# A change to a kernel

A Trainium2 kernel in raw Bass. Each change is traced through the code before it is run; then its result is given, and at the end why.

## The inputs

From the reference program:

~~~python
kernel_name = 'mk_audio_tower_d2_tok_audfeat256_r4_128345'
~~~

The reference program's inputs, by name, type and shape:

~~~text
x: float32 [8, 750, 64]
L0_tok_w_real: float32 [64, 64, 16]
L0_tok_w_imag: float32 [64, 64, 16]
L0_tok_phases: float32 [16]
L0_attn_Wk: float32 [64, 64]
L0_attn_bk: float32 [64]
L0_attn_Wq: float32 [64, 64]
L0_attn_bq: float32 [64]
L0_attn_Wv: float32 [64, 64]
L0_attn_bv: float32 [64]
L0_attn_Wr: float32 [64, 64]
L0_attn_br: float32 [64]
L0_ffn_w1s: float32 [255, 64]
L0_ffn_b1s: float32 [255]
L0_ffn_w2s: float32 [255, 64, 64]
L0_ffn_b2s: float32 [255, 64]
L1_attn_A_log: float32 [64, 16]
L1_attn_W_B: float32 [16, 64]
L1_attn_W_C: float32 [16, 64]
L1_attn_W_delta: float32 [64, 64]
L1_attn_b_delta: float32 [64]
L1_attn_D_param: float32 [64]
L1_ffn_router_w: float32 [8, 64]
L1_ffn_w1: float32 [8, 64, 64]
L1_ffn_b1: float32 [8, 64]
L1_ffn_w2: float32 [8, 64, 64]
L1_ffn_b2: float32 [8, 64]
~~~

## The kernel

This version passes the check below. Parts that the changes do not touch are left out, as marked.

~~~python
from contextlib import ExitStack
import numpy as np
import concourse.bass as bass
from concourse import mybir
F32 = mybir.dt.float32
BF16 = mybir.dt.bfloat16
I32 = mybir.dt.int32
ALU = mybir.AluOpType
ACT = mybir.ActivationFunctionType
AX = mybir.AxisListType.X
B, SIN, D = 8, 750, 64
TAPS = 16
S = SIN - TAPS + 1
J = 7
P = S // J
JA = 4
NA, NB = JA * P, (J - JA) * P
EPS = 1e-5
HEADS, DK = 8, 8
DEPTH = 8
NODES = 2 ** DEPTH - 1
INNER = 2 ** (DEPTH - 1) - 1
PRE = 32
SLOTS = 12
CH = SLOTS // 2
TILE = 128
NT = 78
ROW = 80
STATE = 16
EXPERTS = 8
BT = B * J
SW = S + 1
HALF = SW // 2
LANES = 16
assert (B * S + PRE * (TILE - 1)) // TILE <= NT
def after(step, times, names):
    return times * len(names) + names.index(step) + 1
def rounds(eng, body):
    for u in range(2):
        body(u, u, False)
    with eng.Fori(1, B // 2) as turn:
        for u in range(2):
            body(turn * 2 + u, u, True)
# ... lines 44 to 57 left out
def tiles(eng, seg, first, second=None):
    lo, hi = seg * SEGT, (seg + 1) * SEGT
    if second is None:
        first(lo, 0, seg > 0)
        first(lo + 1, 1, seg > 0)
        with eng.Fori(lo // 2 + 1, hi // 2) as turn:
            first(turn * 2, 0, True)
            first(turn * 2 + 1, 1, True)
        return
    first(lo, 0, seg > 0)
    first(lo + 1, 1, seg > 0)
    second(lo, 0, seg > 0)
    with eng.Fori(lo // 2 + 1, hi // 2) as turn:
        first(turn * 2, 0, True)
        second(turn * 2 - 1, 1, True)
        first(turn * 2 + 1, 1, True)
        second(turn * 2, 0, True)
    second(hi - 1, 1, True)
LN_VEC = ["sum", "mean", "centred", "square_sum", "normal"]
LN_ACT = ["square", "log", "rstd"]
# ... lines 78 to 81 left out
A3V = ["qt0", "qt1", "ctxm", "ksum", "krec", "mixn", "resid"]
A3A = ["et"]
T1P = ["xt", "st", "c0", "c1", "c2", "c3"]
SCP = ["xt", "z", "b0", "c0", "b1", "c1"]
SCA = ["xt0", "xt1", "z", "abs", "exp", "log", "b0", "c0", "b1", "c1"]
SCV = ["relu", "delta", "xd"]
FIV = ["skip", "h0", "h1"]
MOP = ["xt", "route", "ct"] + [f"{n}{g}" for g in range(4) for n in ("up", "rep")] + ["down"]
MOA = ["xt0", "xt1", "exp", "ct0", "ct1"] + [f"gelu{g}" for g in range(4)]
MOV = (["max", "sub", "sum", "rec", "prob", "top1", "eq1", "cand1", "first1", "hot1", "rest", "top2", "eq2", "cand2", "first2",
        "hot2", "both", "topsum", "guard", "guardrec", "kept", "comb"] + [f"gated{g}" for g in range(4)] + ["out"])
PREP_AT = {3: ["xt"], 6: ["z"], 15: ["b0", "c0", "b1", "c1"]}
CHUNKS = [(0, 2), (2, 4), (4, 6), (6, 7)]
T1A = ["xt0", "xt1", "s0", "s1", "s2", "s3"]
T1V = ["bit0", "bit1"] + [f"{n}{q}" for q in range(4) for n in ("pick", "hot")] + [f"lev{l}" for l in range(DEPTH)]
RK_ROWS = 37
RK_GROUPS = RK_ROWS + 4
SEG = 3
SEGT = NT // SEG
def program(nc, x, conv_r, conv_i, phase, att_k, att_qv, att_r, att_i, head_mask, ident, tree_1, tree_2, tree_b2,
            path, tri, tile_base, ssm_a, ssm_b, ssm_c, ssm_dt, ssm_bd, ssm_d, sel_d, sel_y,
            moe_r, moe_1, moe_2, moe_b2, sel_e, out):
    with ExitStack() as ctx:
        def sb(name, shape, dt=F32):
            return ctx.enter_context(nc.sbuf_tensor(name, shape, dt))
        def region(name, words):
            whole = sb(name, [128, words])
            def phase_buffers():
                at = [0]
                def take(shape, dt=F32):
                    n = int(np.prod(shape[1:]))
                    w = n if dt != BF16 else n // 2
                    ap = whole[0:shape[0], at[0]:at[0] + w]
                    at[0] += w
                    assert at[0] <= words, (name, at[0])
                    if dt != F32:
                        ap = ap.bitcast(dt)
                    if len(shape) == 3:
                        ap = ap.rearrange("p (a b) -> p a b", a=shape[1])
                    if len(shape) == 4:
                        ap = ap.rearrange("p (a b c) -> p a b c", a=shape[1], b=shape[2])
                    return ap
                return take
            return phase_buffers
        def sem(name):
            return ctx.enter_context(nc.semaphore(name))
        xi_dram = nc.dram_tensor("xi_dram", [B, S * D], F32, kind="Internal")
        sorted_dram = nc.dram_tensor("sorted_dram", [TILE * NT, ROW], F32, kind="Internal")
        y_dram = nc.dram_tensor("y_dram", [TILE * NT, D], F32, kind="Internal")
        ps = ctx.enter_context(nc.psum_tensor("ps", [128, 8, 512], F32))
# ... lines 132 to 140 left out
        front = region("front", 13900)
        take = front()
# ... lines 143 to 147 left out
        qsm = take([P, 2, BT]); qn = take([P, 2, J * D]); et = take([P, 2, J * D]); qt = take([D, 2, S])
        ctm = take([D, 2, D]); kr = take([D, 2, 2]); mixn = take([D, 2, D])
        take = front()
        rt = take([128, NT, ROW]); ys = take([128, NT, D])
        take = front()
        yg = take([P, BT, D])
        xe = take([65, 2, SW]); ct = take([EXPERTS, 2, SW]); gl = take([128, 2, SW])
        gs = take([128, 4, SW])
        mid = region("mid", 10600)
        take = mid()
        xt = take([65, 2, S]); bits = take([128, 2, S + 1], BF16)
        scr = take([P, 2, 2 * NODES]); pick = take([P, 2, J * NODES])
        take = mid()
        tot = take([P, PRE, BT + 1]); inc = take([P, PRE, BT + 1]); rank = take([P, BT, PRE]); gel = take([P, 2, BT, DEPTH])
        side = take([P, 6, BT]); cnt = take([P, 2, PRE]); cnti = take([P, PRE], I32); slf = take([P, 3, BT])
        cmp = take([1, NT, PRE]); pff = take([1, 2, NT])
        take = mid()
        zt = take([128, 2, 7 * 128]); zz = take([128, 2, 7 * 128])
        take = mid()
        asc = take([128, 8]); wb = take([128, 128]); wc = take([128, 128]); wdt = take([128, 128]); bdc = take([128, 1])
        dsc = take([128, 1]); seld = take([128, 8 * 128]); sely = take([128, 248])
        za = take([128, SW]); zb = take([128, SW]); zl = take([128, SW]); zr = take([128, SW]); yt = take([128, SW]); xp = take([P, J, 2, D])
        mor = take([D, EXPERTS]); mo1 = take([65, EXPERTS * D]); mo2 = take([128, 4 * D]); mob = take([EXPERTS, D])
        sele = take([EXPERTS, EXPERTS * D]); rankw = take([P, EXPERTS])
        small = [take([P, 2, J * EXPERTS]) for _ in range(12)]
        tiny = [take([P, 2, J]) for _ in range(10)]
        oo = take([P, 2, J * D])
        rear = region("rear", PRE * CH * D + PRE * D)
        take = rear()
        w2t = take([128, PRE * CH * D]); b2t = take([SLOTS, PRE * D])
        take = rear()
        xs = take([128, 2, SW]); dl = take([128, 2, SW]); xd = take([128, 2, SW]); brep = take([128, 2, SW]); crep = take([128, 2, SW])
        da = take([128, 2, SW]); xdb = take([128, 2, SW]); hs = take([128, 2, SW]); hc = take([128, 2, SW])
        block = ctx.enter_context(nc.Block())
        s_w = sem("weights_in"); s_cw = sem("conv_weights_in"); s_x = [sem("xw_in0"), sem("xw_in1")]
        s_ph = sem("phase_vec"); s_pha = sem("phase_act"); s_const = sem("constants_set")
        conv_done = sem("conv_done"); h_set = sem("h_set")
        ln_vec = [sem(f"ln{n}_vec") for n in range(4)]; ln_act = [sem(f"ln{n}_act") for n in range(4)]
        xi_out = [sem("xi_out0"), sem("xi_out1")]; xi_in = [sem("xi_in0"), sem("xi_in1")]
        a2p = sem("proj_pe"); a2v = sem("proj_vec"); a2a = sem("proj_act")
        a3p = sem("mix_pe"); a3v = sem("mix_vec"); a3a = sem("mix_act")
        s_sw = sem("scan_weights_in"); sset = sem("scan_const_set"); scp = sem("scan_prep_pe"); sca = sem("scan_prep_act"); scv = sem("scan_prep_vec")
        d_pe = sem("delta_spread"); x_pe = sem("xdelta_spread"); da_act = sem("decay"); xdb_vec = sem("drive"); scan_vec = sem("scanned")
        hc_pool = sem("read_out"); y_sum = sem("y_sum"); fiv = sem("scan_out_vec"); back_pe = sem("back_pe")
        mop = sem("expert_pe"); moa = sem("expert_act"); mov = sem("expert_vec"); hx_pool = sem("residual_pool"); row_out = [sem("row_out0"), sem("row_out1")]
        s_tw = sem("tree_weights_in"); row_set = sem("row_set"); tset = sem("tree_const_set")
        t1p = sem("score_pe"); t1a = sem("score_act"); t1v = sem("score_vec")
        rkv = sem("rank_vec"); rkp = sem("rank_pe"); rka = sem("rank_act")
# ... lines 196 to 199 left out
        def slot(b, u):
            return 8 * b + 16 - 8 * u
        def halves(ap):
            return ap.rearrange("p (n w) -> p n w", n=2)
        def v3(ap, j=J):
            return ap.rearrange("p (j d) -> p j d", j=j)
        @block.sync
        def _(sp):
# ... lines 208 to 210 left out
            def load_window(b, u, again):
                if again:
                    sp.wait_ge(conv_done, b - 1)
                sp.dma_start(xw[0:64, u, :], x[:, b, :]).then_inc(s_x[u], 16)
                sp.dma_start(xw[64:128, u, 0:SIN - 1], x[:, b, 1:SIN]).then_inc(s_x[u], 16)
            def store_xi(b, u, again):
                sp.wait_ge(ln_vec[0], after("normal", b, LN_VEC))
                sp.dma_start(xi_dram[b].rearrange("(p j d) -> p j d", p=P, j=J), xn[:, u, :, 0:D]).then_inc(xi_out[u], 16)
# ... lines 219 to 232 left out
            def load_xi(b, u, again):
                sp.wait_ge(xi_out[u], slot(b, u))
                if again:
                    sp.wait_ge(a3p, after("out", b - 2, A3P))
                sp.dma_start(xi[0:D, u, :], xi_dram[b].rearrange("(c s) -> c s", c=D)).then_inc(xi_in[u], 16)
            rounds(sp, load_xi)
            for n in range(SEG):
                sp.wait_ge(scattered, 16 * BT)
                sp.dma_start(rt[:, n * SEGT:(n + 1) * SEGT, :],
                             sorted_dram.ap().rearrange("(p g) w -> p g w", p=128)[:, n * SEGT:(n + 1) * SEGT, :]
                             ).then_inc(sorted_in[n], 16)
            for n in range(SEG):
                sp.wait_ge(y_act, (n + 1) * SEGT)
                sp.dma_start(y_dram.ap().rearrange("(p g) w -> p g w", p=128)[:, n * SEGT:(n + 1) * SEGT, :],
                             ys[:, n * SEGT:(n + 1) * SEGT, :]).then_inc(y_out, 16)
            sp.wait_ge(y_pe, NT)
            sp.wait_ge(z_act, NT)
            for dst, src in ((asc, ssm_a), (wb, ssm_b), (wc, ssm_c), (wdt, ssm_dt), (bdc, ssm_bd), (dsc, ssm_d), (seld, sel_d),
                             (sely, sel_y), (mor, moe_r), (mo1, moe_1), (mo2, moe_2), (mob, moe_b2), (sele, sel_e)):
                sp.dma_start(dst, src).then_inc(s_sw, 16)
            def store(b, u, again):
                sp.wait_ge(mov, after("out", b, MOV))
                sp.dma_start(out[b].rearrange("(p j) d -> p (j d)", j=J), oo[:, u, :]).then_inc(row_out[u], 16)
            rounds(sp, store)
            sp.wait_ge(row_out[0], slot(B - 2, 0))
            sp.wait_ge(row_out[1], slot(B - 1, 1))
        @block.gpsimd
        def _(pool):
            for dst, src in ((w1t, tree_1), (pth[:, 0:NODES], path), (trs, tri), (w2t, tree_2), (b2t, tree_b2), (base, tile_base)):
                pool.dma_start(dst[:, :], src).then_inc(s_tw, 16)
            pool.wait_ge(tset, 2)
            pool.dma_start(sorted_dram.ap().rearrange("(p g) w -> p g w", p=128),
                           zero[:, :].unsqueeze(1).broadcast_to([128, NT, ROW])).then_inc(zero_out, 16)
            def keep_rows(b, u, again):
                pool.wait_ge(ln_vec[1], after("normal", b, LN_VEC))
                pool.tensor_copy(rows[:, bass.ds(b * J, J), 0:D + 1], xn[:, u, :, :]).then_inc(row_set, 1)
            rounds(pool, keep_rows)
            pool.wait_ge(zero_out, 16)
            pool.wait_ge(row_set, B)
            pool.wait_ge(rkv, RK_ROWS)
            for i in range(BT):
                pool.indirect_dma_start(out=sorted_dram[:, :], out_offset=bass.IndirectOffsetOnAxis(ap=sli[:, 3, i:i + 1], axis=0),
                                        in_=rows[:, i, :], in_offset=None).then_inc(scattered, 16)
            def spread(g, u, again):
                if again:
                    pool.wait_ge(z_pe, g - 1)
                pool.tensor_tensor(zt[:, u, 512:768].rearrange("p (s d) -> p s d", s=4),
                                   rt[:, g, 76:80].unsqueeze(2).broadcast_to([128, 4, D]),
                                   rt[:, g, 0:D].unsqueeze(1).broadcast_to([128, 4, D]), ALU.mult).then_inc(z_pool, 1)
            for n in range(SEG):
                pool.wait_ge(sorted_in[n], 16)
                tiles(pool, n, spread)
            pool.wait_ge(y_out, 16 * SEG)
            for b in range(B):
                for i in range(b * J, (b + 1) * J):
                    pool.indirect_dma_start(out=yg[:, i, :], out_offset=None, in_=y_dram[:, :],
                                            in_offset=bass.IndirectOffsetOnAxis(ap=sli[:, 3, i:i + 1], axis=0)).then_inc(gathered[b], 16)
            for n in range(B // 2 * LANES):
                pool.wait_ge(scan_vec, n + 1)
                if n == 0:
                    pool.wait_ge(sca, after("c1", 0, SCA))
                elif n % LANES == 0:
                    pool.wait_ge(sca, after("c1", n // LANES, SCA))
                if n >= 2:
                    pool.wait_ge(y_sum, n - 1)
                pool.tensor_tensor(hc[:, n % 2, :], hs[:, n % 2, :], crep[:, n % LANES // 8, :], ALU.mult).then_inc(hc_pool, 1)
            def residual(b, u, again):
                pool.wait_ge(ln_vec[3], after("normal", b, LN_VEC))
                if again:
                    pool.wait_ge(row_out[u], slot(b - 2, u))
                pool.tensor_tensor(v3(oo[:, u, :]), v3(h[:, b, :]), xn[:, u, :, 0:D], ALU.add).then_inc(hx_pool, 1)
            rounds(pool, residual)
        @block.tensor
        def _(pe):
            pe.wait_ge(s_ph, 12)
            def conv(b, u, again):
                pe.wait_ge(s_x[u], 2 * slot(b, u))
                if again:
                    pe.wait_ge(h_set, b - 1)
                for j in range(J):
                    for k in range(TAPS // 2):
                        last = pe.matmul(ps[0:P, u, j * D:(j + 1) * D],
                                         xw[:, u, 2 * k + j:2 * k + j + J * (P - 1) + 1:J],
                                         weff[:, k * D:(k + 1) * D], start=(k == 0), stop=(k == TAPS // 2 - 1))
                last.then_inc(conv_done, 1)
# ... lines 318 to 410 left out
            def turn_round(g, u, again):
                pe.wait_ge(z_vec, g + 1)
                pe.wait_ge(z_pool, g + 1)
                if again:
                    pe.wait_ge(z_act, g - 1)
                pe.sem_inc(pe_gate)
                for c in range(7):
                    last = pe.transpose(ps[:, 2 * u + c // 4, (c % 4) * 128:(c % 4 + 1) * 128],
                                        zt[:, u, c * 128:(c + 1) * 128], idm[:, :])
                last.then_inc(z_pe, 1)
            def apply(g, u, again):
                pe.wait_ge(z_act, g + 1)
                if again:
                    pe.wait_ge(y_act, g - 1)
                pe.sem_inc(pe_gate)
                group = pe.value_load(pfi[0:1, bass.ds(g, 1)], min_val=0, max_val=PRE - 1)
                w2v = w2t[:, :].rearrange("p (g c d) -> p g c d", g=PRE, c=CH)
                for c in range(CH):
                    pe.matmul(ps[:, 4 + u, 0:D], zz[:, u, c * 128:(c + 1) * 128], w2v[:, group, c, :],
                              start=(c == 0), stop=False)
                pe.matmul(ps[:, 4 + u, 0:D], zz[0:SLOTS, u, 768:896], b2t[:, :].rearrange("p (g d) -> p g d", g=PRE)[:, group, :],
                          start=False, stop=True).then_inc(y_pe, 1)
            pe.wait_ge(rkv, RK_GROUPS)
            for n in range(SEG):
                pe.wait_ge(sorted_in[n], 16)
                tiles(pe, n, turn_round, apply)
            def prepare(q, part):
                u = q % 2
                if part == "xt":
                    pe.wait_ge(ln_vec[2], after("normal", 2 * q + 1, LN_VEC))
                    if q == 0:
                        pe.wait_ge(y_act, NT)
                        pe.wait_ge(s_sw, 16 * 13)
                    if q >= 2:
                        pe.wait_ge(fiv, after("h1", q - 2, FIV))
                    for j in range(J):
                        last = pe.transpose(ps[:, 6 + j // JA, (j % JA) * P:(j % JA + 1) * P], xp[:, j, :, :].rearrange("p b d -> p (b d)"), idm[0:P, 0:P])
                    last.then_inc(scp, 1)
                if part == "z":
                    pe.wait_ge(sca, after("xt1", q, SCA))
                    pe.wait_ge(sset, 1)
                    for n in range(2):
                        last = pe.matmul(ps[:, 6 + n, 0:HALF], wdt, xs[:, u, n * HALF:(n + 1) * HALF], start=True, stop=True)
                    last.then_inc(scp, 1)
                if part in ("b0", "c0", "b1", "c1"):
                    if part == "b0":
                        pe.wait_ge(sca, after("z", q, SCA))
                    else:
                        pe.wait_ge(sca, after({"c0": "b0", "b1": "c0", "c1": "b1"}[part], q, SCA))
                    r = 64 * int(part[1])
                    w = wb if part[0] == "b" else wc
                    for n in range(2):
                        last = pe.matmul(ps[:, 6 + n, 0:HALF], w[r:r + 64, :], xs[r:r + 64, u, n * HALF:(n + 1) * HALF],
                                         start=True, stop=True)
                    last.then_inc(scp, 1)
            for part in SCP:
                prepare(0, part)
            def sum_states(n):
                pe.wait_ge(hc_pool, n + 1)
                if n % LANES == 0 and n:
                    pe.wait_ge(fiv, after("skip", n // LANES - 1, FIV))
                for m in range(2):
                    last = pe.matmul(ps[:, 4 + m, 0:HALF], sely[:, 120 - 8 * (n % LANES):248 - 8 * (n % LANES)],
                                     hc[:, n % 2, m * HALF:(m + 1) * HALF], start=(n % LANES == 0), stop=(n % LANES == LANES - 1))
                last.then_inc(y_sum, 1)
            def back(q):
                pe.wait_ge(fiv, after("skip", q, FIV))
                if q < B // 2 - 1:
                    pe.wait_ge(sca, after("c1", q + 1, SCA))
                for j in range(J):
                    last = pe.transpose(ps[0:P, 6 + j // 4, (j % 4) * 128:(j % 4 + 1) * 128], yt[:, j:S:J], idm[:, :])
                last.then_inc(back_pe, 1)
            for q in range(B // 2):
                u = q % 2
                for k in range(LANES):
                    n = q * LANES + k
                    r, g = 64 * (k // 8), k % 8
                    if k == 0:
                        pe.wait_ge(scv, after("xd", q, SCV))
                    if n:
                        pe.wait_ge(da_act, n)
                    for m in range(2):
                        last = pe.matmul(ps[:, m, 0:HALF], seld[r:r + 64, g * 128:(g + 1) * 128], dl[r:r + 64, u, m * HALF:(m + 1) * HALF],
                                         start=True, stop=True)
                    last.then_inc(d_pe, 1)
                    if n:
                        pe.wait_ge(xdb_vec, n)
                    for m in range(2):
                        last = pe.matmul(ps[:, 2 + m, 0:HALF], seld[r:r + 64, g * 128:(g + 1) * 128], xd[r:r + 64, u, m * HALF:(m + 1) * HALF],
                                         start=True, stop=True)
                    last.then_inc(x_pe, 1)
                    if k:
                        sum_states(n - 1)
                    if q < B // 2 - 1 and k in PREP_AT:
                        for part in PREP_AT[k]:
# ... lines 506 to 557 left out
        def ln_act_steps(act, n, b, u):
            act.wait_ge(ln_vec[n], after("centred", b, LN_VEC))
            act.activation(sq[:, u, :], xc[:, u, :], ACT.Square).then_inc(ln_act[n], 1)
            act.wait_ge(ln_vec[n], after("square_sum", b, LN_VEC))
            act.activation(lv[:, u, :], vs[:, u, :], ACT.Ln, bias=eps[0:P, :], scale=1.0 / D).then_inc(ln_act[n], 1)
            act.wait_ge(ln_act[n], after("log", b, LN_ACT))
            act.activation(rs[:, u, :], lv[:, u, :], ACT.Exp, scale=-0.5).then_inc(ln_act[n], 1)
# ... lines 565 to 578 left out
        def _(act):
# ... lines 580 to 583 left out
            def conv_out(b, u, again):
                act.wait_ge(conv_done, b + 1)
                act.activation(h[:, b, :], ps[0:P, u, 0:448], ACT.Copy).then_inc(h_set, 1)
                ln_act_steps(act, 0, b, u)
            rounds(act, conv_out)
            def project(b, u, again):
                act.wait_ge(a2p, after("qv", b, A2P))
                if again:
                    act.wait_ge(a3p, after("ctx", b - 2, A3P))
                act.activation(qv[:, u, 0:512], ps[0:P, 2, :], ACT.Copy).then_inc(a2a, 1)
                act.activation(qv[:, u, 512:896], ps[0:P, 3, 0:384], ACT.Copy).then_inc(a2a, 1)
                act.wait_ge(a2v, after("nkmax", b, A2V))
                if again:
# ... lines 597 to 603 left out
            def mix(b, u, again):
                act.wait_ge(a3p, after("et", b, A3P))
                act.activation(et[:, u, :], ps[0:P, 4, 0:448], ACT.Copy).then_inc(a3a, 1)
            skewed(act, project, mix)
            def norm_tree(b, u, again):
                ln_act_steps(act, 1, b, u)
            def scores(b, u, again):
                act.wait_ge(t1p, after("xt", b, T1P))
                act.activation(xt[:, u, 0:NA], ps[0:D + 1, 0, 0:NA], ACT.Copy).then_inc(t1a, 1)
                act.activation(xt[:, u, NA:S], ps[0:D + 1, 1, 0:NB], ACT.Copy).then_inc(t1a, 1)
                for q, (lo, hi) in enumerate(CHUNKS):
                    act.wait_ge(t1p, after(f"c{q}", b, T1P))
                    if q >= 2:
                        act.wait_ge(t1v, after(f"pick{q - 2}", b, T1V))
                    elif not (not again and b == 0):
                        act.wait_ge(t1v, after(f"pick{q + 2}" if q == 0 else "pick3", b - 1, T1V))
                    n = (hi - lo) * NODES
                    act.activation(scr[:, q % 2, 0:n], ps[0:P, 4 + q % 2, 0:n], ACT.Copy).then_inc(t1a, 1)
            skewed(act, norm_tree, scores)
            act.wait_ge(t1v, after("lev7", B - 1, T1V))
# ... lines 624 to 626 left out
            def turned(g, u, again):
                act.wait_ge(z_pe, g + 1)
                if again:
                    act.wait_ge(y_pe, g - 1)
                act.activation(zz[:, u, :], ps[:, 2 * u:2 * u + 2, :].rearrange("p a c -> p (a c)")[:, 0:896], ACT.Copy).then_inc(z_act, 1)
            def result(g, u, again):
                act.wait_ge(y_pe, g + 1)
                act.activation(ys[:, g, :], ps[:, 4 + u, 0:D], ACT.Copy).then_inc(y_act, 1)
            for n in range(SEG):
                tiles(act, n, turned, result)
            def prepare(q, part):
                u = q % 2
                if part == "xt":
                    if q == 0:
                        act.wait_ge(s_sw, 16 * 13)
                        act.wait_ge(sset, 1)
                        act.activation(asc, asc, ACT.Exp).then_inc(sset, 1)
                    for b in (2 * q, 2 * q + 1):
                        ln_act_steps(act, 2, b, b % 2)
                    act.wait_ge(scp, after("xt", q, SCP))
                    dst = xs[:, u, 0:S].rearrange("c (p j) -> c j p", j=J)
                    act.activation(dst[:, 0:JA, :], ps[:, 6, 0:NA].rearrange("c (j p) -> c j p", p=P), ACT.Copy).then_inc(sca, 1)
                    act.activation(dst[:, JA:J, :], ps[:, 7, 0:NB].rearrange("c (j p) -> c j p", p=P), ACT.Copy).then_inc(sca, 1)
                if part == "z":
                    act.wait_ge(scp, after("z", q, SCP))
                    if q:
                        act.wait_ge(scv, after("relu", q - 1, SCV))
                    act.activation(halves(zb), ps[:, 6:8, 0:HALF], ACT.Identity, bias=bdc).then_inc(sca, 1)
                    act.wait_ge(sca, after("z", q, SCA))
                    act.activation(za, zb, ACT.Abs).then_inc(sca, 1)
                    act.wait_ge(sca, after("abs", q, SCA))
                    act.activation(za, za, ACT.Exp, scale=-1.0).then_inc(sca, 1)
                    act.wait_ge(sca, after("exp", q, SCA))
                    if q:
                        act.wait_ge(scv, after("delta", q - 1, SCV))
                    act.activation(zl, za, ACT.Ln, bias=1.0).then_inc(sca, 1)
                if part in ("b0", "c0", "b1", "c1"):
                    if part == "b0" and q:
                        act.wait_ge(xdb_vec, LANES * q)
                        act.wait_ge(hc_pool, LANES * q)
                    act.wait_ge(scp, after(part, q, SCP))
                    dst = (brep if part[0] == "b" else crep)[:, int(part[1]), :]
                    act.activation(halves(dst), ps[:, 6:8, 0:HALF], ACT.Copy).then_inc(sca, 1)
            for part in SCP:
                prepare(0, part)
            for q in range(B // 2):
                for k in range(LANES):
                    n = q * LANES + k
                    act.wait_ge(d_pe, n + 1)
                    if n >= 2:
                        act.wait_ge(scan_vec, n - 1)
                    if n == 0:
                        act.wait_ge(sset, 3)
                    act.activation(halves(da[:, n % 2, :]), ps[:, 0:2, 0:HALF], ACT.Exp, scale=asc[:, k % 8:k % 8 + 1]).then_inc(da_act, 1)
                    if q < B // 2 - 1 and k in PREP_AT:
                        for part in PREP_AT[k]:
                            prepare(q + 1, part)
            def first(b, u, again):
                act.wait_ge(mop, after("xt", b, MOP))
                act.activation(xe[:, u, 0:NA], ps[0:D + 1, 0, 0:NA], ACT.Copy).then_inc(moa, 1)
                act.activation(xe[:, u, NA:S], ps[0:D + 1, 1, 0:NB], ACT.Copy).then_inc(moa, 1)
                act.wait_ge(mov, after("sub", b, MOV))
                act.activation(small[1][:, u, :], small[0][:, u, :], ACT.Exp).then_inc(moa, 1)
                act.wait_ge(mop, after("ct", b, MOP))
                act.activation(ct[:, u, 0:NA], ps[0:EXPERTS, 0, 0:NA], ACT.Copy).then_inc(moa, 1)
                act.activation(ct[:, u, NA:S], ps[0:EXPERTS, 1, 0:NB], ACT.Copy).then_inc(moa, 1)
                for g in range(4):
                    act.wait_ge(mop, after(f"up{g}", b, MOP))
                    if g >= 2:
                        act.wait_ge(mov, after(f"gated{g - 2}", b, MOV))
                    act.activation(halves(gl[:, g % 2, :]), ps[:, 4:6, 0:HALF], ACT.Gelu).then_inc(moa, 1)
            def norm_moe(b, u, again):
                ln_act_steps(act, 3, b, u)
            skewed(act, norm_moe, first)
        @block.vector
        def _(dve):
# ... lines 703 to 716 left out
            dve.wait_ge(s_ph, 3)
            dve.scalar_tensor_tensor(ph[:, 2, :], ph[:, 1, :], -hi, ph[:, 0, :], ALU.mult, ALU.add).then_inc(s_ph, 1)
            dve.wait_ge(s_ph, 4)
            dve.scalar_tensor_tensor(ph[:, 2, :], ph[:, 1, :], -float(two_pi - hi), ph[:, 2, :], ALU.mult, ALU.add).then_inc(s_ph, 1)
# ... lines 721 to 729 left out
            def per_tap(row):
                return ph[:, row, :].unsqueeze(2).broadcast_to([128, 8, D])
# ... lines 732 to 736 left out
            def norm_conv(b, u, again):
                dve.wait_ge(h_set, b + 1)
                if again:
                    dve.wait_ge(xi_out[u], slot(b - 2, u))
                ln_vec_steps(dve, 0, b, u, xn[:, u, :, 0:D])
# ... lines 742 to 752 left out
                def heads(ap):
                    return ap.rearrange("p (j g k) -> p j g k", j=J, g=HEADS)
                def per_head(ap):
                    return ap.rearrange("p (j g) -> p j g", j=J)
# ... lines 757 to 785 left out
            def norm_tree(b, u, again):
                if again:
                    dve.wait_ge(t1p, after("xt", b - 2, T1P))
                    dve.wait_ge(row_set, b - 1)
                ln_vec_steps(dve, 1, b, u, xn[:, u, :, 0:D])
# ... lines 791 to 808 left out
            def step(ins):
                n_rk[0] += 1
                ins.then_inc(rkv, 1)
                dve.wait_ge(rkv, n_rk[0])
# ... lines 813 to 854 left out
            def spread(g, u, again):
                if again:
                    dve.wait_ge(z_pe, g - 1)
                dve.tensor_tensor(zt[:, u, 0:512].rearrange("p (s d) -> p s d", s=8),
                                  rt[:, g, 68:76].unsqueeze(2).broadcast_to([128, 8, D]),
                                  rt[:, g, 0:D].unsqueeze(1).broadcast_to([128, 8, D]), ALU.mult)
                dve.tensor_copy(zt[:, u, 768:768 + SLOTS], rt[:, g, 68:80]).then_inc(z_vec, 1)
            for n in range(SEG):
                dve.wait_ge(sorted_in[n], 16)
                tiles(dve, n, spread)
            def prepare(q, part):
                u = q % 2
                if part == "xt":
                    if q == 0:
                        dve.wait_ge(s_sw, 16 * 13)
                        dve.wait_ge(y_pe, NT)
                        dve.memset(xs[:, :, S:SW], 0.0).then_inc(sset, 1)
                        dve.wait_ge(sset, 2)
                        dve.tensor_scalar(asc, asc, -1.0, None, ALU.mult).then_inc(sset, 1)
                    for b in (2 * q, 2 * q + 1):
                        dve.wait_ge(gathered[b], 16 * J)
                        dve.tensor_tensor(h[:, b, :], yg[:, b * J:(b + 1) * J, :].rearrange("p j d -> p (j d)"), h[:, b, :],
                                          ALU.add).then_inc(h_tree, 1)
                    for b in (2 * q, 2 * q + 1):
                        dve.wait_ge(h_tree, b + 1)
                        if q:
                            dve.wait_ge(scp, after("xt", q - 1, SCP))
                        ln_vec_steps(dve, 2, b, b % 2, xp[:, :, b % 2, :])
                if part == "z":
                    dve.wait_ge(sca, after("z", q, SCA))
                    dve.tensor_scalar(zr, zb, 0.0, None, ALU.max).then_inc(scv, 1)
                    dve.wait_ge(scv, after("relu", q, SCV))
                    dve.wait_ge(sca, after("log", q, SCA))
                    if q >= 2:
                        dve.wait_ge(x_pe, LANES * (q - 1))
                    dve.tensor_tensor(dl[:, u, :], zr, zl, ALU.add).then_inc(scv, 1)
                    dve.wait_ge(scv, after("delta", q, SCV))
                    dve.tensor_tensor(xd[:, u, :], xs[:, u, :], dl[:, u, :], ALU.mult).then_inc(scv, 1)
            for part in SCP:
                prepare(0, part)
            for q in range(B // 2):
                for k in range(LANES):
                    n = q * LANES + k
                    dve.wait_ge(x_pe, n + 1)
                    if k % 8 == 0:
                        dve.wait_ge(sca, after(f"b{k // 8}", q, SCA))
                    if n >= 2:
                        dve.wait_ge(scan_vec, n - 1)
                    dve.tensor_tensor(halves(xdb[:, n % 2, :]), ps[:, 2:4, 0:HALF], halves(brep[:, k // 8, :]), ALU.mult).then_inc(xdb_vec, 1)
                    dve.wait_ge(xdb_vec, n + 1)
                    dve.wait_ge(da_act, n + 1)
                    if n >= 2:
                        dve.wait_ge(hc_pool, n - 1)
                    dve.tensor_tensor_scan(hs[:, n % 2, :], da[:, n % 2, :], xdb[:, n % 2, :], 0.0, ALU.mult, ALU.add).then_inc(scan_vec, 1)
                    if q < B // 2 - 1 and k in PREP_AT:
                        for part in PREP_AT[k]:
                            prepare(q + 1, part)
                dve.wait_ge(y_sum, LANES * (q + 1))
                if q:
                    dve.wait_ge(back_pe, q)
                dve.scalar_tensor_tensor(halves(yt), halves(xs[:, q % 2, :]), dsc, ps[:, 4:6, 0:HALF], ALU.mult, ALU.add).then_inc(fiv, 1)
                dve.wait_ge(back_pe, q + 1)
                for n, (lo, hi) in enumerate(((0, 4), (4, 7))):
                    hv = h[:, 2 * q:2 * q + 2, :].rearrange("p b (j d) -> p j b d", j=J)[:, lo:hi]
                    dve.tensor_tensor(hv, ps[0:P, 6 + n, 0:(hi - lo) * 128].rearrange("p (j b d) -> p j b d", b=2, d=D), hv,
                                      ALU.add).then_inc(fiv, 1)
            dve.wait_ge(fiv, after("h1", B // 2 - 1, FIV))
            for e in range(EXPERTS):
                dve.memset(rankw[:, e:e + 1], float(EXPERTS - e))
            dve.memset(xe[:, :, S:SW], 0.0)
            dve.memset(ct[:, :, S:SW], 0.0).then_inc(sset, 1)
            dve.wait_ge(sset, 4)
            def norm_moe(b, u, again):
                if again:
                    dve.wait_ge(mop, after("xt", b - 2, MOP))
                    dve.wait_ge(hx_pool, b - 1)
                elif b == 0:
                    dve.wait_ge(scp, after("xt", B // 2 - 1, SCP))
                ln_vec_steps(dve, 3, b, u, xn[:, u, :, 0:D])
            def first(b, u, again):
                e3 = [t[:, u, :].rearrange("p (j e) -> p j e", e=EXPERTS) for t in small]
                t2 = [t[:, u, :] for t in tiny]
                def wide(ap):
                    return ap.unsqueeze(2).broadcast_to([P, J, EXPERTS])
                rw = rankw[:, :].unsqueeze(1).broadcast_to([P, J, EXPERTS])
                lg = ps[0:P, 2, 0:J * EXPERTS].rearrange("p (j e) -> p j e", e=EXPERTS)
                def next_(name, ins):
                    ins.then_inc(mov, 1)
                    dve.wait_ge(mov, after(name, b, MOV))
# ... lines 944 to 955 left out
                next_("rest", dve.scalar_tensor_tensor(e3[6], e3[5], -2.0, e3[2], ALU.mult, ALU.add))
# ... lines 957 to 967 left out
                for g in range(4):
                    dve.wait_ge(moa, after(f"gelu{g}", b, MOA))
                    dve.wait_ge(mop, after(f"rep{g}", b, MOP))
                    dve.tensor_tensor(halves(gs[:, g, :]), halves(gl[:, g % 2, :]), ps[:, 6:8, 0:HALF], ALU.mult).then_inc(mov, 1)
                dve.wait_ge(mop, after("down", b, MOP))
                dve.wait_ge(hx_pool, b + 1)
                dve.tensor_tensor(oo[:, u, :], ps[0:P, 3, 0:448], oo[:, u, :], ALU.add).then_inc(mov, 1)
            skewed(dve, norm_moe, first)
def constants():
# ... lines 977 to 988 left out
    c["path"] = path
    tri = np.zeros((P, 2, P), np.float32)
    tri[:, 0, :] = np.triu(np.ones((P, P)), 1)
    tri[:, 1, :] = 1.0
    c["tri"] = tri.reshape(P, 2 * P)
    c["tile_base"] = (np.arange(NT, dtype=np.float32) * TILE).reshape(1, NT)
    sel_d = np.zeros((128, 8, 8, STATE), np.float32)
    for r in range(128):
        sel_d[r, (r % 64) // 8, r % 8, :] = 1.0
    c["sel_d"] = sel_d.reshape(128, 8 * 128)
    sel_y = np.zeros((128, 248), np.float32)
    for r in range(128):
        sel_y[r, 120 + r // STATE] = 1.0
    c["sel_y"] = sel_y
    c["sel_e"] = np.kron(np.eye(EXPERTS), np.ones((1, D))).astype(np.float32)
    return c
def layout(inputs):
# ... lines 1006 to 1008 left out
    for name, key in (("conv_r", "L0_tok_w_real"), ("conv_i", "L0_tok_w_imag")):
# ... lines 1010 to 1019 left out
        node[q] = ([2 ** s - 1 + (q >> (5 - s)) for s in range(6)] + [63 + 2 * q + s for s in range(2)]
                   + [127 + 4 * q + s for s in range(4)])
    w2 = g["L0_ffn_w2s"][node].reshape(PRE, CH, 2, D, D)
    a["tree_2"] = w2.transpose(2, 3, 0, 1, 4).reshape(128, PRE * CH * D)
    a["tree_b2"] = g["L0_ffn_b2s"][node].transpose(1, 0, 2).reshape(SLOTS, PRE * D)
    a["ssm_a"] = g["L1_attn_A_log"].reshape(8, 8 * STATE).T
    a["ssm_b"] = np.tile(g["L1_attn_W_B"].T, (2, 8))
    a["ssm_c"] = np.tile(g["L1_attn_W_C"].T, (2, 8))
    zero = np.zeros((D, D), np.float32)
    a["ssm_dt"] = np.block([[g["L1_attn_W_delta"].T, zero], [zero, g["L1_attn_W_delta"].T]])
    a["ssm_bd"] = np.tile(g["L1_attn_b_delta"], 2)[:, None]
    a["ssm_d"] = np.tile(g["L1_attn_D_param"], 2)[:, None]
    a["moe_r"] = g["L1_ffn_router_w"].T
    w1 = g["L1_ffn_w1"].transpose(1, 0, 2).reshape(D, EXPERTS * D)
    a["moe_1"] = np.concatenate([w1, g["L1_ffn_b1"].reshape(1, EXPERTS * D)])
    a["moe_2"] = g["L1_ffn_w2"].reshape(4, 128, D).transpose(1, 0, 2).reshape(128, 4 * D)
    a["moe_b2"] = g["L1_ffn_b2"]
    return a
_ORDER = ["x", "conv_r", "conv_i", "phase", "att_k", "att_qv", "att_r", "att_i", "head_mask", "ident", "tree_1",
          "tree_2", "tree_b2", "path", "tri", "tile_base", "ssm_a", "ssm_b", "ssm_c", "ssm_dt", "ssm_bd", "ssm_d",
          "sel_d", "sel_y", "moe_r", "moe_1", "moe_2", "moe_b2", "sel_e"]
def kernel(**inputs):
    import concourse.bacc as _bacc
    from concourse.bass_utils import run_bass_kernel_spmd as _run
    nc = _bacc.Bacc("TRN2", target_bir_lowering=False, num_devices=1)
    arrays = {**layout(inputs), **constants()}
    arrays = {name: np.ascontiguousarray(arrays[name]) for name in _ORDER}
    aps = [nc.dram_tensor(f"in_{name}", a.shape, mybir.dt.from_np(a.dtype), kind="ExternalInput").ap()
           for name, a in arrays.items()]
    out = nc.dram_tensor("out", (B, S, D), F32, kind="ExternalOutput").ap()
    program(nc, *aps, out)
    r = _run(nc, [{f"in_{name}": a for name, a in arrays.items()}], core_ids=[0])
    return r.results[0]["out"]
~~~

## The check

Each version is built for the chip and then run in the instruction-level simulator with its race detector on. The run must end, and the outputs must be finite and agree with the reference within bounds. A version can fail by a data race, a semaphore race, a deadlock, NaN or inf, wrong values, a read of memory that it has not written, or a refusal by the build. The simulator fills memory that was never written with NaN and refuses most reads of bytes that still belong to an earlier tile.

## Change 1, to the kernel above

~~~diff
--- before.py
+++ after.py
@@ -85,12 +85,14 @@
 SCP = ["xt", "z", "b0", "c0", "b1", "c1"]
 SCA = ["xt0", "xt1", "z", "abs", "exp", "log", "b0", "c0", "b1", "c1"]
 SCV = ["relu", "delta", "xd"]
+SPA = ["d1", "x1", "d2", "x2"]
+SPP = ["dr", "xr", "d3", "x3"]
 FIV = ["skip", "h0", "h1"]
 MOP = ["xt", "route", "ct"] + [f"{n}{g}" for g in range(4) for n in ("up", "rep")] + ["down"]
 MOA = ["xt0", "xt1", "exp", "ct0", "ct1"] + [f"gelu{g}" for g in range(4)]
 MOV = (["max", "sub", "sum", "rec", "prob", "top1", "eq1", "cand1", "first1", "hot1", "rest", "top2", "eq2", "cand2", "first2",
         "hot2", "both", "topsum", "guard", "guardrec", "kept", "comb"] + [f"gated{g}" for g in range(4)] + ["out"])
-PREP_AT = {3: ["xt"], 6: ["z"], 15: ["b0", "c0", "b1", "c1"]}
+PREP_AT = {2: ["xt"], 5: ["z", "high"], 8: ["middle"], 15: ["b0", "c0", "b1", "c1"]}
 CHUNKS = [(0, 2), (2, 4), (4, 6), (6, 7)]
 T1A = ["xt0", "xt1", "s0", "s1", "s2", "s3"]
 T1V = ["bit0", "bit1"] + [f"{n}{q}" for q in range(4) for n in ("pick", "hot")] + [f"lev{l}" for l in range(DEPTH)]
@@ -151,9 +153,14 @@
         rt = take([128, NT, ROW]); ys = take([128, NT, D])
         take = front()
         yg = take([P, BT, D])
+        take = front()
+        take([P, BT, D])
+        stk = take([96, 2, 4, 2 * SW], BF16)
+        take = front()
+        take([P, BT, D])
         xe = take([65, 2, SW]); ct = take([EXPERTS, 2, SW]); gl = take([128, 2, SW])
         gs = take([128, 4, SW])
-        mid = region("mid", 10600)
+        mid = region("mid", 10960)
         take = mid()
         xt = take([65, 2, S]); bits = take([128, 2, S + 1], BF16)
         scr = take([P, 2, 2 * NODES]); pick = take([P, 2, J * NODES])
@@ -164,8 +171,8 @@
         take = mid()
         zt = take([128, 2, 7 * 128]); zz = take([128, 2, 7 * 128])
         take = mid()
-        asc = take([128, 8]); wb = take([128, 128]); wc = take([128, 128]); wdt = take([128, 128]); bdc = take([128, 1])
-        dsc = take([128, 1]); seld = take([128, 8 * 128]); sely = take([128, 248])
+        asc = take([128, 8]); wb = take([128, 256]); wc = take([128, 256]); wdt = take([128, 128]); bdc = take([128, 1])
+        dsc = take([128, 1]); seld = take([96, 4 * 128], BF16); rest = take([128, 2, SW]); sely = take([128, 248])
         za = take([128, SW]); zb = take([128, SW]); zl = take([128, SW]); zr = take([128, SW]); yt = take([128, SW]); xp = take([P, J, 2, D])
         mor = take([D, EXPERTS]); mo1 = take([65, EXPERTS * D]); mo2 = take([128, 4 * D]); mob = take([EXPERTS, D])
         sele = take([EXPERTS, EXPERTS * D]); rankw = take([P, EXPERTS])
@@ -176,7 +183,7 @@
         take = rear()
         w2t = take([128, PRE * CH * D]); b2t = take([SLOTS, PRE * D])
         take = rear()
-        xs = take([128, 2, SW]); dl = take([128, 2, SW]); xd = take([128, 2, SW]); brep = take([128, 2, SW]); crep = take([128, 2, SW])
+        xs = take([128, 2, SW]); dx = take([128, 2, SW]); part3 = take([128, 3, 2, SW], BF16); brep = take([128, 2, SW]); crep = take([128, 2, SW])
         da = take([128, 2, SW]); xdb = take([128, 2, SW]); hs = take([128, 2, SW]); hc = take([128, 2, SW])
         block = ctx.enter_context(nc.Block())
         s_w = sem("weights_in"); s_cw = sem("conv_weights_in"); s_x = [sem("xw_in0"), sem("xw_in1")]
@@ -186,7 +193,8 @@
         xi_out = [sem("xi_out0"), sem("xi_out1")]; xi_in = [sem("xi_in0"), sem("xi_in1")]
         a2p = sem("proj_pe"); a2v = sem("proj_vec"); a2a = sem("proj_act")
         a3p = sem("mix_pe"); a3v = sem("mix_vec"); a3a = sem("mix_act")
-        s_sw = sem("scan_weights_in"); sset = sem("scan_const_set"); scp = sem("scan_prep_pe"); sca = sem("scan_prep_act"); scv = sem("scan_prep_vec")
+        s_sw = sem("scan_weights_in"); sset = sem("scan_const_set"); spa = sem("parts_act"); spp = sem("parts_pool"); stk_in = [sem("stacked0"), sem("stacked1")]; s_sel = sem("selectors_in")
+        scp = sem("scan_prep_pe"); sca = sem("scan_prep_act"); scv = sem("scan_prep_vec")
         d_pe = sem("delta_spread"); x_pe = sem("xdelta_spread"); da_act = sem("decay"); xdb_vec = sem("drive"); scan_vec = sem("scanned")
         hc_pool = sem("read_out"); y_sum = sem("y_sum"); fiv = sem("scan_out_vec"); back_pe = sem("back_pe")
         mop = sem("expert_pe"); moa = sem("expert_act"); mov = sem("expert_vec"); hx_pool = sem("residual_pool"); row_out = [sem("row_out0"), sem("row_out1")]
@@ -247,9 +255,18 @@
                              ys[:, n * SEGT:(n + 1) * SEGT, :]).then_inc(y_out, 16)
             sp.wait_ge(y_pe, NT)
             sp.wait_ge(z_act, NT)
-            for dst, src in ((asc, ssm_a), (wb, ssm_b), (wc, ssm_c), (wdt, ssm_dt), (bdc, ssm_bd), (dsc, ssm_d), (seld, sel_d),
+            for dst, src in ((asc, ssm_a), (wb, ssm_b), (wc, ssm_c), (wdt, ssm_dt), (bdc, ssm_bd), (dsc, ssm_d),
                              (sely, sel_y), (mor, moe_r), (mo1, moe_1), (mo2, moe_2), (mob, moe_b2), (sele, sel_e)):
                 sp.dma_start(dst, src).then_inc(s_sw, 16)
+            for q in range(B // 2):
+                if q >= 2:
+                    sp.wait_ge(x_pe, LANES * (q - 1))
+                sp.wait_ge(spa, after("x2", q, SPA))
+                sp.wait_ge(spp, after("x3", q, SPP))
+                for r in range(4):
+                    for i in range(3):
+                        sp.dma_start(stk[32 * i:32 * i + 32, q % 2, r, :],
+                                     part3[32 * r:32 * r + 32, i, :, :].rearrange("p a w -> p (a w)")).then_inc(stk_in[q % 2], 16)
             def store(b, u, again):
                 sp.wait_ge(mov, after("out", b, MOV))
                 sp.dma_start(out[b].rearrange("(p j) d -> p (j d)", j=J), oo[:, u, :]).then_inc(row_out[u], 16)
@@ -283,10 +300,23 @@
                 pool.wait_ge(sorted_in[n], 16)
                 tiles(pool, n, spread)
             pool.wait_ge(y_out, 16 * SEG)
+            pool.wait_ge(y_pe, NT)
+            pool.wait_ge(z_act, NT)
+            pool.dma_start(seld, sel_d).then_inc(s_sel, 16)
             for b in range(B):
                 for i in range(b * J, (b + 1) * J):
                     pool.indirect_dma_start(out=yg[:, i, :], out_offset=None, in_=y_dram[:, :],
                                             in_offset=bass.IndirectOffsetOnAxis(ap=sli[:, 3, i:i + 1], axis=0)).then_inc(gathered[b], 16)
+            def remainders(q):
+                for k, name in enumerate(("d1", "x1")):
+                    pool.wait_ge(spa, after(name, q, SPA))
+                    pool.tensor_tensor(rest[:, k, :], dx[:, k, :], part3[:, 0, k, :], ALU.subtract).then_inc(spp, 1)
+            def low_parts(q):
+                for k, name in enumerate(("d2", "x2")):
+                    pool.wait_ge(spa, after(name, q, SPA))
+                    pool.tensor_tensor(part3[:, 2, k, :], rest[:, k, :], part3[:, 1, k, :], ALU.subtract).then_inc(spp, 1)
+            remainders(0)
+            low_parts(0)
             for n in range(B // 2 * LANES):
                 pool.wait_ge(scan_vec, n + 1)
                 if n == 0:
@@ -296,6 +326,10 @@
                 if n >= 2:
                     pool.wait_ge(y_sum, n - 1)
                 pool.tensor_tensor(hc[:, n % 2, :], hs[:, n % 2, :], crep[:, n % LANES // 8, :], ALU.mult).then_inc(hc_pool, 1)
+                if n % LANES == 6 and n // LANES < B // 2 - 1:
+                    remainders(n // LANES + 1)
+                if n % LANES == 9 and n // LANES < B // 2 - 1:
+                    low_parts(n // LANES + 1)
             def residual(b, u, again):
                 pool.wait_ge(ln_vec[3], after("normal", b, LN_VEC))
                 if again:
@@ -440,7 +474,7 @@
                     pe.wait_ge(ln_vec[2], after("normal", 2 * q + 1, LN_VEC))
                     if q == 0:
                         pe.wait_ge(y_act, NT)
-                        pe.wait_ge(s_sw, 16 * 13)
+                        pe.wait_ge(s_sw, 16 * 12)
                     if q >= 2:
                         pe.wait_ge(fiv, after("h1", q - 2, FIV))
                     for j in range(J):
@@ -457,10 +491,9 @@
                         pe.wait_ge(sca, after("z", q, SCA))
                     else:
                         pe.wait_ge(sca, after({"c0": "b0", "b1": "c0", "c1": "b1"}[part], q, SCA))
-                    r = 64 * int(part[1])
-                    w = wb if part[0] == "b" else wc
+                    w = (wb if part[0] == "b" else wc)[:, 128 * int(part[1]):128 * int(part[1]) + 128]
                     for n in range(2):
-                        last = pe.matmul(ps[:, 6 + n, 0:HALF], w[r:r + 64, :], xs[r:r + 64, u, n * HALF:(n + 1) * HALF],
+                        last = pe.matmul(ps[:, 6 + n, 0:HALF], w, xs[:, u, n * HALF:(n + 1) * HALF],
                                          start=True, stop=True)
                     last.then_inc(scp, 1)
             for part in SCP:
@@ -484,19 +517,21 @@
                 u = q % 2
                 for k in range(LANES):
                     n = q * LANES + k
-                    r, g = 64 * (k // 8), k % 8
+                    sel = seld[:, k % 4 * 128:(k % 4 + 1) * 128]
                     if k == 0:
-                        pe.wait_ge(scv, after("xd", q, SCV))
+                        pe.wait_ge(stk_in[u], 16 * 12 * (q // 2 + 1))
+                    if n == 0:
+                        pe.wait_ge(s_sel, 16)
                     if n:
                         pe.wait_ge(da_act, n)
                     for m in range(2):
-                        last = pe.matmul(ps[:, m, 0:HALF], seld[r:r + 64, g * 128:(g + 1) * 128], dl[r:r + 64, u, m * HALF:(m + 1) * HALF],
+                        last = pe.matmul(ps[:, m, 0:HALF], sel, stk[:, u, k // 4, m * HALF:(m + 1) * HALF],
                                          start=True, stop=True)
                     last.then_inc(d_pe, 1)
                     if n:
                         pe.wait_ge(xdb_vec, n)
                     for m in range(2):
-                        last = pe.matmul(ps[:, 2 + m, 0:HALF], seld[r:r + 64, g * 128:(g + 1) * 128], xd[r:r + 64, u, m * HALF:(m + 1) * HALF],
+                        last = pe.matmul(ps[:, 2 + m, 0:HALF], sel, stk[:, u, k // 4, SW + m * HALF:SW + (m + 1) * HALF],
                                          start=True, stop=True)
                     last.then_inc(x_pe, 1)
                     if k:
@@ -638,7 +673,7 @@
                 u = q % 2
                 if part == "xt":
                     if q == 0:
-                        act.wait_ge(s_sw, 16 * 13)
+                        act.wait_ge(s_sw, 16 * 12)
                         act.wait_ge(sset, 1)
                         act.activation(asc, asc, ACT.Exp).then_inc(sset, 1)
                     for b in (2 * q, 2 * q + 1):
@@ -660,6 +695,16 @@
                     if q:
                         act.wait_ge(scv, after("delta", q - 1, SCV))
                     act.activation(zl, za, ACT.Ln, bias=1.0).then_inc(sca, 1)
+                if part == "high":
+                    if q:
+                        act.wait_ge(stk_in[(q - 1) % 2], 16 * 12 * ((q - 1) // 2 + 1))
+                    for k, name in enumerate(("delta", "xd")):
+                        act.wait_ge(scv, after(name, q, SCV))
+                        act.activation(part3[:, 0, k, :], dx[:, k, :], ACT.Copy).then_inc(spa, 1)
+                if part == "middle":
+                    for k, name in enumerate(("dr", "xr")):
+                        act.wait_ge(spp, after(name, q, SPP))
+                        act.activation(part3[:, 1, k, :], rest[:, k, :], ACT.Copy).then_inc(spa, 1)
                 if part in ("b0", "c0", "b1", "c1"):
                     if part == "b0" and q:
                         act.wait_ge(xdb_vec, LANES * q)
@@ -667,7 +712,7 @@
                     act.wait_ge(scp, after(part, q, SCP))
                     dst = (brep if part[0] == "b" else crep)[:, int(part[1]), :]
                     act.activation(halves(dst), ps[:, 6:8, 0:HALF], ACT.Copy).then_inc(sca, 1)
-            for part in SCP:
+            for part in ("xt", "z", "high", "middle", "b0", "c0", "b1", "c1"):
                 prepare(0, part)
             for q in range(B // 2):
                 for k in range(LANES):
@@ -866,7 +911,7 @@
                 u = q % 2
                 if part == "xt":
                     if q == 0:
-                        dve.wait_ge(s_sw, 16 * 13)
+                        dve.wait_ge(s_sw, 16 * 12)
                         dve.wait_ge(y_pe, NT)
                         dve.memset(xs[:, :, S:SW], 0.0).then_inc(sset, 1)
                         dve.wait_ge(sset, 2)
@@ -885,11 +930,11 @@
                     dve.tensor_scalar(zr, zb, 0.0, None, ALU.max).then_inc(scv, 1)
                     dve.wait_ge(scv, after("relu", q, SCV))
                     dve.wait_ge(sca, after("log", q, SCA))
-                    if q >= 2:
-                        dve.wait_ge(x_pe, LANES * (q - 1))
-                    dve.tensor_tensor(dl[:, u, :], zr, zl, ALU.add).then_inc(scv, 1)
+                    if q:
+                        dve.wait_ge(spp, after("xr", q - 1, SPP))
+                    dve.tensor_tensor(dx[:, 0, :], zr, zl, ALU.add).then_inc(scv, 1)
                     dve.wait_ge(scv, after("delta", q, SCV))
-                    dve.tensor_tensor(xd[:, u, :], xs[:, u, :], dl[:, u, :], ALU.mult).then_inc(scv, 1)
+                    dve.tensor_tensor(dx[:, 1, :], xs[:, u, :], dx[:, 0, :], ALU.mult).then_inc(scv, 1)
             for part in SCP:
                 prepare(0, part)
             for q in range(B // 2):
@@ -992,10 +1037,10 @@
     tri[:, 1, :] = 1.0
     c["tri"] = tri.reshape(P, 2 * P)
     c["tile_base"] = (np.arange(NT, dtype=np.float32) * TILE).reshape(1, NT)
-    sel_d = np.zeros((128, 8, 8, STATE), np.float32)
-    for r in range(128):
-        sel_d[r, (r % 64) // 8, r % 8, :] = 1.0
-    c["sel_d"] = sel_d.reshape(128, 8 * 128)
+    sel_d = np.zeros((96, 4, 8, STATE), np.float32)
+    for r in range(96):
+        sel_d[r, (r % 32) // 8, r % 8, :] = 1.0
+    c["sel_d"] = sel_d.reshape(96, 4 * 128)
     sel_y = np.zeros((128, 248), np.float32)
     for r in range(128):
         sel_y[r, 120 + r // STATE] = 1.0
@@ -1023,9 +1068,10 @@
     a["tree_2"] = w2.transpose(2, 3, 0, 1, 4).reshape(128, PRE * CH * D)
     a["tree_b2"] = g["L0_ffn_b2s"][node].transpose(1, 0, 2).reshape(SLOTS, PRE * D)
     a["ssm_a"] = g["L1_attn_A_log"].reshape(8, 8 * STATE).T
-    a["ssm_b"] = np.tile(g["L1_attn_W_B"].T, (2, 8))
-    a["ssm_c"] = np.tile(g["L1_attn_W_C"].T, (2, 8))
     zero = np.zeros((D, D), np.float32)
+    for name, key in (("ssm_b", "L1_attn_W_B"), ("ssm_c", "L1_attn_W_C")):
+        w = np.tile(g[key].T, (1, 8))
+        a[name] = np.block([[w, np.zeros_like(w)], [np.zeros_like(w), w]])
     a["ssm_dt"] = np.block([[g["L1_attn_W_delta"].T, zero], [zero, g["L1_attn_W_delta"].T]])
     a["ssm_bd"] = np.tile(g["L1_attn_b_delta"], 2)[:, None]
     a["ssm_d"] = np.tile(g["L1_attn_D_param"], 2)[:, None]
~~~

### Trace

1. Hunks in order.
 - Name lists: `SPA` and `SPP` (4 entries each); `PREP_AT` now `{2: xt, 5: z, high, 8: middle, 15: b0..c1}`.
 - `front`: `stk` [96,2,4,1472] bf16 behind `yg`, sharing words with `xe/ct/gl/gs`.
 - `mid`: 10960 words; `wb`, `wc` 256 wide, `seld` bf16 [96,512], new `rest`.
 - `rear`: `dx` and `part3` replace `dl` and `xd`.
 - Semaphores `spa`, `spp`, `stk_in[2]`, `s_sel`.
 - Sync: 12 weight loads instead of 13; 12 stacking DMAs per q.
 - Pool: load of `seld`; `remainders`, `low_parts`.
 - PE: `s_sw` count; K=128 b/c matmuls; spread matmuls from `stk`.
 - Act: `high`, `middle`. Vector: `dx` and its new wait. Host: `sel_d`, `ssm_b`, `ssm_c`.

2. Space. S=735, P=105, SW=736, HALF=368. `stk` takes 11776/2=5888 words at 3584, ending at 9472. The `xe` group ends at 3584+7360=10944, under 13900. `mid`: 8+256+256+128+1+1+256+1472+248=2626; five SW buffers give 6306; `xp` 7202; `mor` to `mob` 8042; `sele` and `rankw` 8562; `small` 9906; `tiny` 10046; `oo` 10942, under 10960. `rear`: 1472+1472+2208+6*1472=13984, under 14336. Growth is 1440 bytes per partition; the whole total cannot be formed because other allocations are left out.

3. Is the `seld` load legal, with fp32 `sel_d` going into bf16? `pool.dma_start(seld, sel_d)` is on the Pool queue, and the Trainium skill's DMA page ties a cast during DMA to SWDGE, so the issuing engine is right. Shapes are [96,512] on both sides. Its words 650 to 906 lie under `zt` (0 to 1792). `pool.wait_ge(z_act, NT)` puts every transpose of `zt` behind it. PE waits `s_sel` 16 at n=0.

4. Weight count: asc, wb, wc, wdt, bdc, dsc, sely, mor, mo1, mo2, mob, sele are 12. PE, Act and Vector all wait `16 * 12`. Consistent.

5. Index arithmetic. `stk[32*i+c, u, r]` holds `part3[32*r+c, i]`. Step k uses r=k//4 and g=k%4, so channel 32*(k//4)+8*(k%4)+s=8k+s, the same as 64*(k//8)+8*(k%8)+s before. k=0 gives 0, k=7 gives 56, k=15 gives 120. `sel_d[r, (r % 32) // 8, r % 8, :]` picks the three parts of that channel, and the matmul adds them. High, middle and low bf16 parts carry about 24 bits, and selectors are 0 or 1, so the spread keeps near-fp32 accuracy. Both operands are bf16, start at partition 0 with K=96, and write 368 fp32 columns in one bank.

6. b/c weights: `np.block` gives 128×256; columns 0:128 hold w on rows 0–63 and zero below, columns 128:256 the reverse. All 128 rows of `xs` contribute, the wrong batch times zero. `xs` is finite: Act fills 0:S, Vector sets the last column, and PE's z part waited `sset` 1 and `xt1`.

7. Ordering of `dx`. Vector writes `dx[:, 0]` for q>=1 after `spp` "xr" of q-1. Pool reaches xr only after `spa` d1 and x1, so Act's reads are finished too. The product waits `scv` "delta" first. This covers the lost double buffer.

8. Ordering of `part3` and `rest`. Act's `high` for q=1 waits `stk_in[0]`>=192, q=2 `stk_in[1]`>=192, q=3 `stk_in[0]`>=384: all twelve DMAs of q-1. Those were issued after `spa` x2 and `spp` x3, so Pool's reads of parts 0 and 1 are done. Can Pool overwrite part 2 while a DMA reads it? `low_parts(q)` waits `spa` d2, which Act increments after that `stk_in` wait; no. `rest` is rewritten after `spa` d1 of q, later on Act's in-order queue than its read for q-1. `middle` waits dr and xr, so `rest` is written before being read.

9. Ordering of `stk`. For q=2 sync waits `x_pe` 16, for q=3 32: the earlier reads of that slot, d and x matmuls alike since MATMULs complete in order. PE waits 192 for q=0 and 1, 384 for q=2 and 3. Can batch 2 help meet the 192 wait? It needs `x_pe` 16, which comes after PE passed that wait. No ambiguous increments.

10. Are the old contents under `stk` still in use? It covers `rt` and `ys`. Pool waited `y_out` 48 before `remainders(0)`, and sync waits `spp` x3; Vector's and Pool's reads of `rt` precede their increments. At the end, Vector's memsets of `xe` and `ct` wait "h1" of the last q, after `back_pe` and all spread matmuls. Closed.

11. Deadlock, start. Act runs xt, z, high, middle, b0. high needs Vector's delta and xd; middle needs Pool's `remainders(0)`, which follow non-blocking gathers and need only d1 and x1. PE waits for b0's predecessor z, already signalled. No cycle.

12. Deadlock, loop. At k=2 Act and Vector do the norm after step 2; PE's xt follows `sum_states(1)`, and its `fiv` wait concerns the previous round, which Vector ended before this one. At k=5 z and high need Vector's z, which comes before scan 6. Pool after hc 6 gets d1 and x1, gives dr and xr; Act's middle at k=8 takes them. Pool after hc 9 takes d2 and x2; scan 9 needs decay 9, issued after middle. At k=15 b0 needs hc_pool 16(q+1), reachable. Last q=3 skips preparation on Act, Vector and Pool. PE's call body and the placement of `back` are left out; the printed part asks `q < B // 2 - 1` too.

13. Remaining operands. Pool subtracts bf16 from fp32 in SBUF only; for mixed input types on `tensor_tensor` the Trainium skill gives no prohibition and no explicit confirmation, a small residual doubt. Stacking DMAs keep bf16 to bf16 on the sync queue, partitions on dim 0, rows contiguous. Column 735 is covered since `zb`, `zl` and `zr` are filled to SW, so no NaN enters.

14. No fault was found. The riskiest access is Act's overwrite of the single-buffered `part3` while stacking DMAs may still read it; `act.wait_ge(stk_in[(q - 1) % 2], 16 * 12 * ((q - 1) // 2 + 1))` closes it. The forecast is a pass, with doubt left for unseen space totals and mixed-type Pool operands.

Verdict before the run: it passes the check (chance of passing: 85 in 100).

### Result

The version passed the check.

## Why change 1 passed

A near version deadlocked:

~~~text
DeadlockException: Deadlock detected!
simulate(): machine quiescent with 42 timeline(s) still parked — deadlock:
  core 0 I-216: parked on SemWait { wait: SyncWait { sync_type: semaphore, id: 129, ant_name: Some("parts_act"), wait_mode: sem_ge_imm, wait_value: Some(8), wait_reg: None }, receive_overhead_ns: 0 }
  core 0 I-3087: parked on SemWait { wait: SyncWait { sync_type: semaphore, id: 139, ant_name: Some("decay"), wait_mode: sem_ge_imm, wait_value: Some(7), wait_reg: None }, receive_overhead_ns: 29 }
  core 0 I-4825: parked on SemWait { wait: SyncWait { sync_type: semaphore, id: 130, ant_name: Some("parts_pool"), wait_mode: sem_ge_imm, wait_value
~~~

From that version to this one (the hunks that bear on the fault; one other is left out):

~~~diff
--- before.py
+++ after.py
@@ -93,5 +93,5 @@
 MOV = (["max", "sub", "sum", "rec", "prob", "top1", "eq1", "cand1", "first1", "hot1", "rest", "top2", "eq2", "cand2", "first2",
         "hot2", "both", "topsum", "guard", "guardrec", "kept", "comb"] + [f"gated{g}" for g in range(4)] + ["out"])
-PREP_AT = {2: ["xt"], 5: ["z", "split"], 15: ["b0", "c0", "b1", "c1"]}
+PREP_AT = {2: ["xt"], 5: ["z", "high"], 8: ["middle"], 15: ["b0", "c0", "b1", "c1"]}
 CHUNKS = [(0, 2), (2, 4), (4, 6), (6, 7)]
 T1A = ["xt0", "xt1", "s0", "s1", "s2", "s3"]
@@ -308,12 +308,14 @@
                     pool.indirect_dma_start(out=yg[:, i, :], out_offset=None, in_=y_dram[:, :],
                                             in_offset=bass.IndirectOffsetOnAxis(ap=sli[:, 3, i:i + 1], axis=0)).then_inc(gathered[b], 16)
-            def split(q):
+            def remainders(q):
                 for k, name in enumerate(("d1", "x1")):
                     pool.wait_ge(spa, after(name, q, SPA))
                     pool.tensor_tensor(rest[:, k, :], dx[:, k, :], part3[:, 0, k, :], ALU.subtract).then_inc(spp, 1)
+            def low_parts(q):
                 for k, name in enumerate(("d2", "x2")):
                     pool.wait_ge(spa, after(name, q, SPA))
                     pool.tensor_tensor(part3[:, 2, k, :], rest[:, k, :], part3[:, 1, k, :], ALU.subtract).then_inc(spp, 1)
-            split(0)
+            remainders(0)
+            low_parts(0)
             for n in range(B // 2 * LANES):
                 pool.wait_ge(scan_vec, n + 1)
@@ -326,5 +328,7 @@
                 pool.tensor_tensor(hc[:, n % 2, :], hs[:, n % 2, :], crep[:, n % LANES // 8, :], ALU.mult).then_inc(hc_pool, 1)
                 if n % LANES == 6 and n // LANES < B // 2 - 1:
-                    split(n // LANES + 1)
+                    remainders(n // LANES + 1)
+                if n % LANES == 9 and n // LANES < B // 2 - 1:
+                    low_parts(n // LANES + 1)
             def residual(b, u, again):
                 pool.wait_ge(ln_vec[3], after("normal", b, LN_VEC))
@@ -692,5 +696,5 @@
                         act.wait_ge(scv, after("delta", q - 1, SCV))
                     act.activation(zl, za, ACT.Ln, bias=1.0).then_inc(sca, 1)
-                if part == "split":
+                if part == "high":
                     if q:
                         act.wait_ge(stk_in[(q - 1) % 2], 16 * 12 * ((q - 1) // 2 + 1))
@@ -698,4 +702,5 @@
                         act.wait_ge(scv, after(name, q, SCV))
                         act.activation(part3[:, 0, k, :], dx[:, k, :], ACT.Copy).then_inc(spa, 1)
+                if part == "middle":
                     for k, name in enumerate(("dr", "xr")):
                         act.wait_ge(spp, after(name, q, SPP))
~~~

The riskiest place is the exchange between the Act and Pool queues inside the scan loop. Pool runs `remainders(n // LANES + 1)` only after hc 6, and hc 6 needs `scan_vec` 7. Scan 6 waits for `da_act` 7, and Act issues that decay at k=6. Act must therefore not wait for "dr" before k=6. `PREP_AT = {2: ["xt"], 5: ["z", "high"], 8: ["middle"], ...}` keeps that order. At k=5 Act only sends d1 and x1, decays 6 to 8 follow, and "middle" waits for "dr" and "xr" at k=8. `low_parts` after hc 9 then finds d2 and x2 sent before decay 9.

The near version's single "split" at k=5 also held the waits for "dr" and "xr". For q=1 "dr" is `parts_pool` 5, due after hc 6, so Act never issued decay 6. The message fits: a wait for "decay" at 7, and "parts_act" at 8, the sync queue's wait for x2 of q=1 (4+3+1). The cut line is likely Act's wait for "dr"; its value is not printed. The rule comes from the code: each queue runs in order, so a wait may not precede the instruction that its own release needs.

On a chip. No chip run of this version is shown, and a pass in the simulator leaves that open.

The trace in hindsight. The forecast was right. Step 12 decided it: it puts high at k=5, Pool's remainders after hc 6 and middle at k=8. It leaves out the link that hc 6 needs decay 6, which Act issues between the two parts. Step 14 ranks the `part3` overwrite as riskiest, while the near run broke on the loop order. Step 8 closes `rest` with Act's queue order, which covers Act's read; Pool's own read of it is covered because d1 of q waits `stk_in`, whose DMAs waited for `spp` x3 of q-1. The pass settles, for the checker, the unseen space total and the mixed-type Pool operands of steps 2 and 13. Step 12's placement of `back` rested on left-out lines.

To carry over. Where a split computation passes back and forth between two in-order queues inside a pipelined loop, check for each wait whether the loop step that releases it needs an instruction queued behind that wait.
